# Two transformer layers with decayed attention and quantized feed-forward weights

A Trainium2 kernel in raw Bass for eight cores, and a series of changes to it. Each change is traced through the code, then its result is given.

The kernel is written as five instruction queues (`pe`, `dve`, `act`, `pool`, `sp`); `do` and `dma` return a semaphore token, and later calls list the tokens they must wait for. Layer 0 normalizes 16 chunks of 128 rows into `xnat`, transposes them by DMA into `XN`, projects values into `V`, and for each of four 512-token blocks forms masked scores in `P` and accumulates attention plus a 4-bit-rounded feed-forward. Layer 1 renormalizes the same chunks, overwrites `XN` and `V`, and adds a decayed linear attention whose residual goes to `res_d`. In the background, absolute sums of W1 and W2 give thresholds, and `quant` rewrites both as ternary fp8 in buffers that earlier stages have finished with. The last loop runs the second feed-forward; its first block uses plain products and later ones a seven-product block scheme, with PSUM banks handed round by `take` and `freed`.

## The inputs

The reference program's inputs, by name, type and shape, before any split over the cores:

~~~text
L0_attn_x: float32 [8, 2048, 1024]
L0_attn_Wq: float32 [1024, 1024]
L0_attn_Wk: float32 [1024, 1024]
L0_attn_Wv: float32 [1024, 1024]
L0_attn_Wo: float32 [1024, 1024]
L0_attn_Wd: float32 [1, 1024]
L0_attn_bd: float32 [1]
L0_attn_out_scale: float32 [1]
L0_ffn_kernel: float32 [1024, 1024]
L0_ffn_bias: float32 [1024]
L0_ffn_a: float32 [1024, 16]
L0_ffn_b: float32 [16, 1024]
L1_attn_W_write: float32 [1024, 1024]
L1_attn_W_read: float32 [1024, 1024]
L1_attn_decay: float32 []
L1_attn_log_alpha: float32 []
L1_ffn_W1: float32 [4096, 1024]
L1_ffn_b1: float32 [4096]
L1_ffn_W2: float32 [1024, 4096]
L1_ffn_b2: float32 [1024]
~~~

## The kernel

This version passes the check below.

~~~python
import numpy as np
import ml_dtypes
import concourse.bass as bass
import concourse.mybir as mybir
from concourse.bass_utils import run_bass_kernel_spmd
F32 = mybir.dt.float32
BF16 = mybir.dt.bfloat16
FP8 = mybir.dt.float8e4
AF = mybir.ActivationFunctionType
ALU = mybir.AluOpType
AX = mybir.AxisListType
D = 1024
T = 2048
NC8 = 8
NT = 4
TS = 512
NCH = 16
DFF = 4096
NF = 32
CH = 2064
PAD = 16
NEG = -1.0e30
MAGIC = 12582912.0
EPS_LN = 1.0e-5
EPS_BN = 1.0e-5
EPS_LD = 1.0e-8
S_RX, S_CT, S_B1, S_IN = 0, 16, 80, 112
S_N = 128
class Queue:
    def __init__(self, nc, ctx, name):
        cm = nc.semaphore("s_" + name)
        self.sem = cm.__enter__()
        ctx.append(cm)
        self.count = 0
        self.prog = []
    def do(self, fn, *after):
        self.count += 1
        self.prog.append((after, fn, self.sem, 1))
        return (self.sem, self.count)
    def quiet(self, fn, *after):
        self.prog.append((after, fn, None, 0))
    def emit(self, eng):
        seen = {}
        for after, fn, sem, inc in self.prog:
            for tok in after:
                if tok is None:
                    continue
                s, v = tok
                if seen.get(s.name, 0) < v:
                    seen[s.name] = v
                    eng.wait_ge(s, v)
            inst = fn(eng)
            if inst is not None and inc:
                inst.then_inc(sem, inc)
class Chan:
    def __init__(self, nc, ctx, name):
        cm = nc.semaphore("d_" + name)
        self.sem = cm.__enter__()
        ctx.append(cm)
        self.count = 0
    def dma(self, q, dst, src, *after, **kw):
        self.count += 16
        q.prog.append((after, lambda e: e.dma_start(dst, src, **kw), self.sem, 16))
        return (self.sem, self.count)
    def turn(self, q, dst, src, *after):
        self.count += 16
        q.prog.append((after, lambda e: e.dma_start_transpose(dst, src), self.sem, 16))
        return (self.sem, self.count)
def build_nc():
    nc = bass.Bass("TRN2", target_bir_lowering=False)
    ctx = []
    def din(name, shape, dt=F32):
        return nc.dram_tensor(name, shape, dt, kind="ExternalInput").ap()
    x_in = din("x", [T, D])
    Wq = din("Wq", [D, D])
    Wk = din("Wk", [D, D])
    Wv = din("Wv", [D, D])
    WoT = din("WoT", [D, D])
    Wd = din("Wd", [1, D])
    kern = din("kern", [D, D])
    b0_in = din("b0", [1, D])
    aT_in = din("aT", [16, D])
    bm_in = din("bm", [16, D])
    Ww = din("Ww", [D, D])
    WrT = din("WrT", [D, D])
    W1T = din("W1T", [D, DFF])
    W2T = din("W2T", [DFF, D])
    b2_in = din("b2", [1, D])
    small_in = din("small", [128, S_N])
    tabF = din("tabF", [128, 2048])
    negT = din("negT", [128, 1024], BF16)
    out = nc.dram_tensor("out", [T, D], F32, kind="ExternalOutput").ap()
    res_d = nc.dram_tensor("res_d", [T, D], F32, kind="Internal").ap()
    bnc = nc.dram_tensor("bnc", [1, 16], F32, kind="Internal").ap()
    def sb(name, shape, dt):
        cm = nc.sbuf_tensor(name, shape, dt)
        h = cm.__enter__()
        ctx.append(cm)
        return h
    def chan(name):
        return Chan(nc, ctx, name)
    XN = sb("XN", [128, NC8 * CH], BF16)
    V = sb("V", [128, NCH * 1024], BF16)
    R = [sb(f"R{k}", [128, 8192], BF16) for k in range(6)]
    P = sb("P", [128, NCH * 512], BF16)
    XR = sb("XR", [128, 4096], F32)
    MS = sb("MS", [128, 512], F32)
    CV = sb("CV", [128, 512], F32)
    b2r = sb("b2r", [128, 1024], F32)
    xnat = sb("xnat", [128, 2048], BF16)
    small = sb("smallS", [128, S_N], F32)
    col = sb("col", [128, 208], F32)
    A8 = sb("A8", [128, 1024], FP8)
    Rf = [r.ap().bitcast(F32) for r in R]
    R8 = [r.ap().bitcast(FP8) for r in R]
    PF = P.ap().bitcast(F32)
    mask = [Rf[0][:, 512 * k:512 * k + 512] for k in range(3)]
    Bc = Rf[0][:, 1536:2048]
    DT = Rf[0][:, 2048:2560]
    b0r = Rf[0][:, 2560:3584]
    NG = R[0][:, 7168:7680]
    A8b = sb("A8b", [128, 1024], FP8)
    A8s = [A8[:, :], A8b[:, :]]
    wdr = PF[:, 0:1024]
    wdp = [PF[:, 1024 * k:1024 * k + 1024] for k in range(1, 4)]
    aTs = xnat[0:16, 0:1024]
    bms = xnat[0:16, 1024:2048]
    g_sb = R[1][:, 0:4096]
    slot4 = [Rf[3][:, 1024 * k:1024 * k + 1024] for k in range(4)]
    slot4 += [Rf[4][:, 1024 * k:1024 * k + 1024] for k in range(4)]
    rbuf = [slot4[c % 6] for c in range(NCH)]
    st_slot = [slot4[6], slot4[7], Rf[1][:, 2048:3072], Rf[1][:, 3072:4096]]
    pb = []
    for k in range(8):
        cm = nc.psum_tensor(f"pb{k}", [128, 512], F32)
        pb.append(cm.__enter__())
        ctx.append(cm)
    pe = Queue(nc, ctx, "pe")
    dve = Queue(nc, ctx, "dve")
    act = Queue(nc, ctx, "act")
    pool = Queue(nc, ctx, "pool")
    sp = Queue(nc, ctx, "sp")
    ncol = [0]
    def cols(n=1):
        a = ncol[0]
        ncol[0] += n
        assert ncol[0] <= 208
        return col[:, a:a + n]
    c_eps, c_eld, c_mh = cols(), cols(), cols()
    st = [cols(12) for _ in range(2)]
    mv = [cols(2) for _ in range(3)]
    lnv = [cols() for _ in range(3)]
    rs = [cols() for _ in range(3)]
    r1 = [cols() for _ in range(3)]
    nm = [cols() for _ in range(3)]
    logit = cols(16)
    ldt = cols(16)
    ld = cols(16)
    wsum = small[:, S_CT:S_CT + 64]
    wmx = cols(5)
    wmr = cols()
    r0, s0 = cols(), cols()
    gs, gsr = cols(2), cols(2)
    thr, nthr = cols(2), cols(2)
    eg, gam, lg, alp = cols(), cols(), cols(), cols()
    rx = cols(16)
    osc = small[:, S_IN + 1:S_IN + 2]
    ldb_t = cols(16)
    def ps_ring():
        freed = [None] * 8
        nxt = [0]
        def take():
            b = nxt[0]
            nxt[0] = (b + 1) % 8
            return b
        return freed, take
    freed, take = ps_ring()
    def group(b, pairs, osl=None):
        n = len(pairs)
        tok = None
        for k, pr in enumerate(pairs):
            lhs, rhs = pr[0], pr[1]
            toks = list(pr[2:])
            if k == 0:
                toks += [freed[b]]
            o = pb[b][:, :] if osl is None else pb[b][:, 0:osl]
            fn = (lambda t, o=o, lhs=lhs, rhs=rhs, f=(k == 0), l=(k == n - 1):
                  t.matmul(o, lhs, rhs, start=f, stop=l))
            if k == n - 1:
                tok = pe.do(fn, *toks)
            else:
                pe.quiet(fn, *toks)
        return tok
    def xn(dc, t0, n):
        a = dc * CH + PAD + t0
        return XN[:, a:a + n]
    def xkey(dc, i):
        a = dc * CH + PAD - 1 + 128 * i
        return XN[:, a:a + 128]
    ch_c = [chan(f"c{k}") for k in range(9)]
    t_small = ch_c[0].dma(act, small[:, :], small_in)
    dve.quiet(lambda v: v.memset(c_eps, EPS_LN))
    dve.quiet(lambda v: v.memset(c_eld, EPS_LD))
    t_cst = dve.do(lambda v: v.memset(c_mh, -0.5))
    t_z = None
    for dc in range(NC8):
        t_z = dve.do(lambda v, dc=dc: v.memset(XN[:, dc * CH:dc * CH + PAD], 0.0))
    def rows(w, k, n=1):
        if n == 1:
            return bass.AP(w.tensor, k * 128 * D, [[D, 128], [1, D]])
        return bass.AP(w.tensor, k * 128 * D, [[D, 128], [128 * D, n], [1, D]])
    ch_v = [chan(f"wv{k}") for k in range(8)]
    ch_o = [chan(f"wo{k}") for k in range(8)]
    t_v, t_o = [], []
    for k in range(8):
        t_v.append(ch_v[k].dma(pool, R[0][:, k * 1024:(k + 1) * 1024], rows(Wv, k)))
        t_o.append(ch_o[k].dma(pool, R[1][:, k * 1024:(k + 1) * 1024], rows(WoT, k)))
    xr = [XR[:, 1024 * k:1024 * k + 1024] for k in range(4)]
    xna = [xnat[:, 0:1024], xnat[:, 1024:2048]]
    ch_x = [chan(f"x{k}") for k in range(4)]
    ch_ys = [chan(f"ys{k}") for k in range(6)]
    xr_free = [None] * 4
    nat_free = [()] * 2
    st_free = [None] * 2
    seq = [0]
    def ln_stats(buf, *after):
        n = seq[0]
        seq[0] += 1
        a, b = n % 2, n % 3
        ta = dve.do(lambda v: v.bn_stats(st[a][:, 0:6], buf[:, 0:512]), st_free[a], after[0])
        tb = dve.do(lambda v: v.bn_stats(st[a][:, 6:12], buf[:, 512:1024]), after[-1])
        tc = dve.do(lambda v: v.bn_aggr(mv[b], st[a]), ta, tb)
        st_free[a] = tc
        td = act.do(lambda s: s.activation(lnv[b], mv[b][:, 1:2], AF.Ln, bias=c_eps), tc, t_cst)
        te = act.do(lambda s: s.activation(rs[b], lnv[b], AF.Exp, scale=-0.5), td)
        return n, b, tc, te
    def ln_norm(h, buf):
        n, b, tc, te = h
        o = xna[n % 2]
        tok = dve.do(lambda v: v.tensor_scalar(o, buf, mv[b][:, 0:1], rs[b], ALU.subtract, ALU.mult),
                     te, *nat_free[n % 2])
        return tok
    XN3 = XN.ap().rearrange("p (a c) -> p a c", a=NC8)
    ch_tr = [chan(f"tr{k}") for k in range(2)]
    def ln_turn(h, tok, c):
        a = h[0] % 2
        xn_tok[c] = ch_tr[a].turn(sp, XN3[:, :, PAD + 128 * c:PAD + 128 * c + 128], xna[a], tok, t_z)
        nat_free[a] = (xn_tok[c],)
    Wvo = R[2]
    def ev_act_scale(o, b, scale, tok, *after):
        t = act.do(lambda s: s.activation(o, pb[b][:, :], AF.Copy, scale=scale), tok, *after)
        freed[b] = t
        return t
    def ev_act(o, b, tok, *after, n=512):
        t = act.do(lambda s: s.copy(o, pb[b][:, 0:n]), tok, *after)
        freed[b] = t
        return t
    banks = [take() for _ in range(8)]
    vo_done = [None] * 8
    for k in range(8):
        for dc in range(8):
            fn = (lambda t, k=k, dc=dc: t.matmul(
                pb[banks[dc]][:, :], R[0][:, k * 1024 + dc * 128:k * 1024 + (dc + 1) * 128],
                R[1][:, k * 1024:k * 1024 + 512], start=(k == 0), stop=(k == 7)))
            if k == 7:
                vo_done[dc] = pe.do(fn, t_v[k], t_o[k])
            else:
                pe.quiet(fn, t_v[k], t_o[k])
    wvo_tok = [None] * 16
    for dc in range(8):
        wvo_tok[2 * dc] = ev_act_scale(Wvo[:, dc * 1024:dc * 1024 + 512], banks[dc], osc, vo_done[dc], t_small)
    def vo_second(dc):
        b = take()
        tok = group(b, [(R[0][:, k * 1024 + dc * 128:k * 1024 + (dc + 1) * 128],
                         R[1][:, k * 1024 + 512:k * 1024 + 1024]) for k in range(8)])
        wvo_tok[2 * dc + 1] = ev_act_scale(Wvo[:, dc * 1024 + 512:dc * 1024 + 1024], b, osc, tok)
        return tok
    xn_tok = [None] * NCH
    h0 = [None] * NCH
    nrm = [None] * NCH
    lgt = [None] * NCH
    x_tok = [None] * NCH
    wd_tok = [None]
    wd_p = [None] * NCH
    def x_load(c):
        gate = t_o[6] if c == 0 else None
        x_tok[c] = ch_x[c % 4].dma(sp, xr[c % 4], bass.AP(x_in.tensor, c * 128 * D, [[D, 128], [1, D]]),
                                   xr_free[c % 4], gate)
    def ln0_a(c):
        h0[c] = ln_stats(xr[c % 4], x_tok[c])
    def ln0_b(c):
        nrm[c] = ln_norm(h0[c], xr[c % 4])
        xr_free[c % 4] = nrm[c]
        ln_turn(h0[c], nrm[c], c)
        o = xna[h0[c][0] % 2]
        wd_p[c] = pool.do(lambda g: g.tensor_tensor(wdp[c % 3], o, wdr, ALU.mult),
                          wd_tok[0], nrm[c], lgt[c - 3] if c > 2 else None)
        nat_free[h0[c][0] % 2] += (wd_p[c],)
        if c + 4 < NCH:
            x_load(c + 4)
    def ln0_c(c):
        lgt[c] = act.do(lambda s: s.activation(wdp[c % 3], wdp[c % 3], AF.Copy,
                                               accum_out=logit[:, c:c + 1]), wd_p[c])
    for c in range(4):
        x_load(c)
    wd_tok[0] = ch_c[2].dma(sp, wdr, bass.AP(Wd.tensor, 0, [[0, 128], [1, D]]))
    ch_w = [chan(f"w{k}") for k in range(8)]
    t_ww, t_wr, t_q, t_k = [], [], [], []
    for k in range(2):
        t_ww.append(ch_w[k].dma(pool, R[3][:, k * 4096:(k + 1) * 4096], rows(Ww, 4 * k, 4), x_tok[3]))
        t_wr.append(ch_w[2 + k].dma(pool, R[4][:, k * 4096:(k + 1) * 4096], rows(WrT, 4 * k, 4)))
    t_vo2 = None
    for dc in range(8):
        t_vo2 = vo_second(dc)
        if dc == 1:
            ln0_a(0)
        if dc == 2:
            ln0_a(1)
            ln0_b(0)
        if dc == 3:
            ln0_a(2)
            ln0_b(1)
        if dc == 6:
            ln0_a(3)
            ln0_b(2)
    vtok = [[None, None] for _ in range(NCH)]
    def vproj(c, W, wt):
        for hf in range(2):
            b = take()
            prs = []
            for dc in range(NC8):
                prs.append((xn(dc, 128 * c, 128), W[:, dc * 1024 + hf * 512:dc * 1024 + hf * 512 + 512],
                            wt[2 * dc + hf]) + ((xn_tok[c],) if dc == 0 else ()))
            tok = group(b, prs)
            vtok[c][hf] = ev_act(V[:, c * 1024 + hf * 512:c * 1024 + hf * 512 + 512], b, tok)
        return tok
    for c in range(NCH):
        ln0_c(c)
        if c + 4 < NCH:
            ln0_a(c + 4)
        if c + 3 < NCH:
            ln0_b(c + 3)
        t_vp = vproj(c, Wvo, wvo_tok)
        if c in (4, 6):
            k = c // 2 - 2
            t_q.append(ch_w[4 + k].dma(pool, R[0][:, k * 4096:(k + 1) * 4096], rows(Wq, 4 * k, 4), t_vo2))
            t_k.append(ch_w[6 + k].dma(pool, R[1][:, k * 4096:(k + 1) * 4096], rows(Wk, 4 * k, 4)))
    t_a = ch_c[4].dma(pool, aTs, aT_in, *nat_free[0])
    t_b = ch_c[5].dma(pool, bms, bm_in, *nat_free[1])
    t1 = act.do(lambda s: s.activation(eg, small[:, S_IN + 2:S_IN + 3], AF.Exp, scale=-1.0), t_small)
    t_al = act.do(lambda s: s.activation(alp, small[:, S_IN + 3:S_IN + 4], AF.Exp))
    t1 = dve.do(lambda v: v.tensor_scalar_add(gam, eg, 1.0), t1)
    t1 = dve.do(lambda v: v.reciprocal(gam, gam), t1)
    t_lg = act.do(lambda s: s.activation(lg, gam, AF.Ln), t1)
    t_rx = act.do(lambda s: s.activation(rx, small[:, S_RX:S_RX + 16], AF.Exp, scale=lg), t_lg)
    t1 = dve.do(lambda v: v.tensor_scalar(ldt, logit, small[:, S_IN:S_IN + 1], None, ALU.add), lgt[15])
    t1 = act.do(lambda s: s.activation(ldt, ldt, AF.Exp, scale=-1.0), t1)
    t1 = dve.do(lambda v: v.tensor_scalar_add(ldt, ldt, 1.0), t1)
    t1 = dve.do(lambda v: v.reciprocal(ldt, ldt), t1)
    t_ld = act.do(lambda s: s.activation(ld, ldt, AF.Ln, bias=c_eld), t1, t_cst)
    t_ldb = [None] * NT
    ldb_c = [ldb_t, logit, ldt]
    def ldb(j, i):
        return ldb_c[j][:, i:i + 1]
    for j in range(3):
        t_ldb[j] = dve.do(lambda v, j=j: v.tensor_tensor(
            ldb_c[j], ld, small[:, S_CT + 16 * j:S_CT + 16 * j + 16], ALU.mult), t_ld, t_small)
    Wp = XR.ap().bitcast(BF16)
    wp_tok = [None] * 16
    for dc in range(8):
        for hf in range(2):
            b = take()
            t_wm = group(b, [(R[3][:, k * 1024 + dc * 128:k * 1024 + (dc + 1) * 128],
                              R[4][:, k * 1024 + hf * 512:k * 1024 + hf * 512 + 512],
                              t_ww[k // 4], t_wr[k // 4]) for k in range(8)])
            wp_tok[2 * dc + hf] = ev_act_scale(
                Wp[:, dc * 1024 + hf * 512:dc * 1024 + hf * 512 + 512], b, alp, t_wm, t_al, *nrm[12:])
    G = R[5]
    g_tok = [None] * 16
    t_gm = None
    for dc in range(8):
        for hf in range(2):
            b = take()
            t_gm = group(b, [(R[0][:, k * 1024 + dc * 128:k * 1024 + (dc + 1) * 128],
                              R[1][:, k * 1024 + hf * 512:k * 1024 + hf * 512 + 512],
                              t_q[k // 4], t_k[k // 4]) for k in range(8)])
            g_tok[2 * dc + hf] = ev_act_scale(
                G[:, dc * 1024 + hf * 512:dc * 1024 + hf * 512 + 512], b, 1.0 / 32.0, t_gm)
    kqf = [Rf[3][:, 0:2048], Rf[3][:, 2048:4096], Rf[4][:, 0:2048], Rf[4][:, 2048:4096]]
    ch_kn = [chan(f"kn{k}") for k in range(4)]
    ch_t = [chan(f"t{k}") for k in range(3)]
    ngm = A8.ap().bitcast(BF16)
    t_b2 = ch_c[3].dma(sp, b2r[:, :], bass.AP(b2_in.tensor, 0, [[0, 128], [1, D]]))
    t_m1 = ch_c[6].dma(sp, MS[:, :], tabF[:, 1024:1536])
    t_c1 = ch_c[7].dma(sp, CV[:, :], tabF[:, 1536:2048])
    t_n1 = ch_c[8].dma(sp, ngm, negT[:, 512:1024])
    t_kn = []
    for k in range(4):
        t_kn.append(ch_kn[k].dma(sp, kqf[k], rows(kern, 2 * k, 2), t_wm))
    t_tab = ch_t[0].dma(sp, Rf[0][:, 1536:2560], tabF[:, 0:1024], t_gm)
    t_ng = ch_t[1].dma(sp, NG, negT[:, 0:512])
    t_b0 = ch_t[2].dma(sp, b0r, bass.AP(b0_in.tensor, 0, [[0, 128], [1, D]]))
    for k in range(4):
        t1 = dve.do(lambda v, k=k: v.reduce_max(wmx[:, k:k + 1], kqf[k], axis=AX.X,
                                                apply_absolute_value=True), t_kn[k])
    t1 = dve.do(lambda v: v.reduce_max(wmx[:, 4:5], wmx[:, 0:4], axis=AX.X), t1)
    t1 = pool.do(lambda g: g.tensor_reduce(wmr[0:1, :], wmx[:, 4:5], axis=AX.C, op=ALU.max), t1)
    ch_bn = chan("bn")
    t1 = ch_bn.dma(pool, bnc[0:1, 0:1], wmr[0:1, :], t1)
    t1 = ch_bn.dma(pool, wmr, bass.AP(bnc.tensor, 0, [[0, 128], [1, 1]]), t1)
    t1 = dve.do(lambda v: v.tensor_scalar_mul(s0, wmr, 1.0 / 7.0), t1)
    t_r0 = dve.do(lambda v: v.reciprocal(r0, s0), t1)
    t_kq = []
    for k in range(4):
        t1 = dve.do(lambda v, k=k: v.tensor_scalar(kqf[k], kqf[k], r0, MAGIC, ALU.mult, ALU.add), t_r0)
        t_kq.append(dve.do(lambda v, k=k: v.tensor_scalar(kqf[k], kqf[k], -MAGIC, s0, ALU.add, ALU.mult), t1))
    Wf = R[2]
    wf_tok = [None] * 16
    def lora(dc, hf):
        b = take()
        tok = pe.do(lambda t: t.matmul(pb[b][:, :], aTs[:, dc * 128:(dc + 1) * 128],
                                       bms[:, hf * 512:hf * 512 + 512], start=True, stop=True),
                    t_a, t_b, freed[b])
        nat_free[0] = nat_free[1] = (tok,)
        src = kqf[dc // 2][:, (dc % 2) * 1024 + hf * 512:(dc % 2) * 1024 + hf * 512 + 512]
        t = dve.do(lambda v: v.tensor_tensor(Wf[:, dc * 1024 + hf * 512:dc * 1024 + hf * 512 + 512],
                                             pb[b][:, :], src, ALU.add), tok, t_kq[dc // 2], t_vp)
        freed[b] = t
        wf_tok[2 * dc + hf] = t
    gt = [None] * 8
    def gproj(j):
        for ec in range(8):
            b = take()
            prs = [(G[:, dc * 1024 + ec * 128:dc * 1024 + (ec + 1) * 128], xn(dc, TS * j, TS),
                    g_tok[2 * dc + ec // 4]) for dc in range(8)]
            prs[0] = prs[0] + tuple(xn_tok[4 * j:4 * j + 4])
            tok = group(b, prs)
            gt[ec] = ev_act(g_sb[:, ec * 512:(ec + 1) * 512], b, tok, t_gm)
            yield ec, tok
    ch_st = [chan(f"st{k}") for k in range(4)]
    st_used = [None] * 4
    st_n = [0]
    st_land = [None] * 64
    def stat_load(u):
        k = u % 4
        if u < 32:
            dc, q = divmod(u, 4)
            src = bass.AP(W1T.tensor, 128 * dc * DFF + q * 1024, [[DFF, 128], [1, 1024]])
        else:
            src = rows(W2T, u - 32)
        fr = st_used[k] if u >= 4 else wf_tok[15]
        st_land[u] = ch_st[k].dma(sp, st_slot[k], src, fr)
    def stat_unit(n=1):
        for _ in range(n):
            u = st_n[0]
            if u >= 64:
                return
            st_n[0] += 1
            k = u % 4
            st_used[k] = act.do(lambda s, k=k, u=u: s.activation(
                st_slot[k], st_slot[k], AF.Abs, accum_out=wsum[:, u:u + 1]), st_land[u], t_ldb[2])
            if u + 4 < 64:
                stat_load(u + 4)
    t_thr = [None]
    ch_bt = chan("bt")
    def thr_sums():
        dve.quiet(lambda v: v.reduce_sum(gs[:, 0:1], wsum[:, 0:32], axis=AX.X), st_used[3])
        tb = dve.do(lambda v: v.reduce_sum(gs[:, 1:2], wsum[:, 32:64], axis=AX.X))
        t1 = pool.do(lambda g: g.tensor_reduce(gsr[0:1, :], gs, axis=AX.C, op=ALU.add), tb)
        t1 = ch_bt.dma(sp, bnc[0:1, 2:4], gsr[0:1, :], t1)
        t_thr[0] = ch_bt.dma(sp, gsr, bass.AP(bnc.tensor, 2, [[0, 128], [1, 2]]), t1)
    def thr_scale():
        t1 = pool.do(lambda g: g.tensor_scalar(gsr, gsr, 1.0 / (DFF * D), EPS_BN, ALU.mult, ALU.add), t_thr[0])
        pool.quiet(lambda g: g.tensor_scalar(thr, gsr, 0.5, None, ALU.mult), t1)
        t_thr[0] = pool.do(lambda g: g.tensor_scalar(nthr, gsr, -0.5, None, ALU.mult))
    mk_free = [None] * 3
    mk_tok = {}
    p_tok = [None] * NCH
    sgrp = [(j, i) for j in range(NT) for i in range(4 * j, NCH)]
    def mask_make(n):
        if n >= len(sgrp):
            return
        j, i = sgrp[n]
        k = i - 4 * j
        m = n % 3
        if k < 4:
            w = 128 * (k + 1)
            u0 = 384 - 128 * k
            t1 = dve.do(lambda v: v.scalar_tensor_tensor(
                mask[m][:, 0:w], DT[:, u0:u0 + w], ld[:, i:i + 1], NG[:, u0:u0 + w], ALU.mult, ALU.add),
                t_ld, t_tab, t_ng, mk_free[m])
            mk_tok[n] = act.do(lambda s: s.activation(mask[m][:, 0:w], mask[m][:, 0:w], AF.Exp), t1)
        else:
            mk_tok[n] = act.do(lambda s: s.activation(
                mask[m], Bc, AF.Exp, bias=ldb(j, i), scale=ld[:, i:i + 1]), t_ldb[j], t_tab, mk_free[m])
    def scores0(j):
        for i in range(4 * j, NCH):
            n = sgrp.index((j, i))
            k = i - 4 * j
            w = 128 * (k + 1) if k < 4 else 512
            m = n % 3
            b = take()
            tok = group(b, [(xn(ec, 128 * i, 128), g_sb[:, ec * 512:ec * 512 + w], gt[ec], xn_tok[i])
                            for ec in range(8)], osl=w)
            mask_make(n + 2)
            t3 = dve.do(lambda v, i=i, b=b, m=m, w=w: v.tensor_tensor(
                P[:, i * 512:i * 512 + w], pb[b][:, 0:w], mask[m][:, 0:w], ALU.mult), tok, mk_tok[n])
            mk_free[m] = t3
            freed[b] = t3
            p_tok[i] = t3
            yield k
    xb_tok = [None] * NCH
    xl_tok = [None] * NCH
    y_tok = [None] * NCH
    b2_tok = [None] * NCH
    ch_xp = [chan(f"xp{k}") for k in range(6)]
    def resid_load(c):
        fr = wf_tok[15] if c < 6 else y_tok[c - 6]
        xl_tok[c] = ch_xp[c % 6].dma(pool, rbuf[c], bass.AP(x_in.tensor, c * 128 * D, [[D, 128], [1, D]]), fr)
    def resid_bias(c):
        xb_tok[c] = pool.do(lambda g: g.tensor_add(rbuf[c], rbuf[c], b0r), xl_tok[c], t_b0)
    def out0(c):
        bs = [take(), take()]
        m = c % 4
        n_s = NCH - c
        seqs = []
        for hf in range(2):
            for d in range(8):
                seqs.append((hf, xn(d, 128 * c, 128), Wf[:, d * 1024 + hf * 512:d * 1024 + hf * 512 + 512],
                             (wf_tok[2 * d + hf],)))
            for i in range(c, NCH):
                seqs.append((hf, P[:, i * 512 + 128 * m:i * 512 + 128 * m + 128],
                             V[:, i * 1024 + hf * 512:i * 1024 + hf * 512 + 512], (p_tok[i], vtok[i][hf])))
        tot = 8 + n_s
        cnt = [0, 0]
        toks = [None, None]
        for hf, lhs, rhs, af in seqs:
            f, l = cnt[hf] == 0, cnt[hf] == tot - 1
            cnt[hf] += 1
            af = af + ((freed[bs[hf]],) if f else ())
            fn = (lambda t, hf=hf, lhs=lhs, rhs=rhs, f=f, l=l:
                  t.matmul(pb[bs[hf]][:, :], lhs, rhs, start=f, stop=l))
            if l:
                toks[hf] = pe.do(fn, *af)
            else:
                pe.quiet(fn, *af)
        buf = rbuf[c]
        te = []
        for hf in range(2):
            t = dve.do(lambda v, hf=hf: v.tensor_tensor(
                buf[:, hf * 512:hf * 512 + 512], pb[bs[hf]][:, :], buf[:, hf * 512:hf * 512 + 512], ALU.add),
                toks[hf], xb_tok[c])
            freed[bs[hf]] = t
            te.append(t)
        h = ln_stats(buf, te[0], te[1])
        b = h[1]
        ta = dve.do(lambda v: v.tensor_scalar_add(r1[b], rs[b], 1.0), h[3])
        tb = dve.do(lambda v: v.tensor_scalar(nm[b], mv[b][:, 0:1], rs[b], -1.0, ALU.mult, ALU.mult))
        tn = ln_norm(h, buf)
        tr = act.do(lambda s: s.activation(buf, buf, AF.Identity, bias=nm[b], scale=r1[b]), tn, tb)
        b2_tok[c] = pool.do(lambda g: g.tensor_add(buf, buf, b2r[:, :]), tr, t_b2)
        ln_turn(h, tn, c)
        return toks[1]
    def scores1(j):
        for i in range(4 * j + 4):
            k = i - 4 * j
            off = 128 * k if k > 0 else 0
            n = TS - off
            b = take()
            prs = [(xkey(ec, i), xn(ec, TS * j + off, n)) for ec in range(8)]
            prs[0] = prs[0] + (xn_tok[i], t_z) + tuple(xn_tok[4 * j:4 * j + 4])
            tok = group(b, prs, osl=n)
            a = i * 512
            if k >= 0:
                t = dve.do(lambda v, b=b, a=a, off=off, n=n: v.tensor_tensor(
                    P[:, a + off:a + 512], pb[b][:, 0:n], MS[:, 0:n], ALU.mult), tok, t_ms)
            else:
                t = dve.do(lambda v, b=b, a=a, k=k: v.scalar_tensor_tensor(
                    P[:, a:a + 512], pb[b][:, :], rx[:, -k - 1:-k], CV[:, :], ALU.mult, ALU.mult),
                    tok, t_rx, t_cv)
            freed[b] = t
            p_tok[i] = t
            yield i
    def pv1(c):
        m = c % 4
        buf = rbuf[c]
        for hf in range(2):
            b = take()
            tok = group(b, [(P[:, i * 512 + 128 * m:i * 512 + 128 * m + 128],
                             V[:, i * 1024 + hf * 512:i * 1024 + hf * 512 + 512], p_tok[i], vtok[i][hf])
                            for i in range(c + 1)])
            t = dve.do(lambda v, hf=hf, b=b: v.tensor_tensor(
                buf[:, hf * 512:hf * 512 + 512], pb[b][:, :], buf[:, hf * 512:hf * 512 + 512], ALU.add),
                tok, b2_tok[c])
            freed[b] = t
        y_tok[c] = ch_ys[c % 6].dma(pool, bass.AP(res_d.tensor, c * 128 * D, [[D, 128], [1, D]]), buf, t)
    xrs = [XR[:, 1024 * k:1024 * k + 1024] for k in range(4)]
    stage = st_slot + xrs
    ch_g = [chan(f"g{k}") for k in range(8)]
    stage_free = [None] * 8
    order = [0, 1, 2, 3] * 8 + [0, 1, 4, 5, 6, 7] * 6
    q_n = [0]
    q_a = [None, None]
    w1_tok = [None] * 4
    w2_tok = [None] * NF
    def w1q(fb, dc, f0, n):
        a = (fb % 2) * 8192 + dc * 1024 + f0
        return R8[5 if fb < 2 else 2][:, a:a + n]
    def w2q(fc, c0, n):
        a = (fc % 16) * 1024 + c0
        return R8[fc // 16][:, a:a + n]
    def quant_unit(*after):
        u = q_n[0]
        if u >= 64:
            return
        q_n[0] += 1
        s = order[u]
        if u < 32:
            fb, dc = divmod(u, 8)
            src = bass.AP(W1T.tensor, 128 * dc * DFF + fb * 1024, [[DFF, 128], [1, 1024]])
            dst = w1q(fb, dc, 0, 1024)
            e = 0
        else:
            fc = u - 32
            src = rows(W2T, fc)
            dst = w2q(fc, 0, 1024)
            e = 1
        t = ch_g[s].dma(sp, stage[s], src, stage_free[s])
        a = u % 2
        ta = dve.do(lambda v: v.tensor_scalar(A8s[a], stage[s], nthr[:, e:e + 1], None, ALU.is_lt, saturate=False),
                    t, q_a[a], t_thr[0])
        return (u, s, a, e, dst, ta)
    def quant_land(hq, *after):
        u, s, a, e, dst, ta = hq
        tb = dve.do(lambda v: v.scalar_tensor_tensor(
            dst, stage[s], thr[:, e:e + 1], A8s[a], ALU.is_gt, ALU.subtract, saturate=False), ta, *after)
        q_a[a] = tb
        stage_free[s] = tb
        if u < 32:
            w1_tok[u // 8] = tb
        else:
            w2_tok[u - 32] = tb
    q_open = []
    def quant(n, *after):
        for _ in range(n):
            hq = quant_unit()
            if hq is not None:
                q_open.append(hq)
            while len(q_open) > (1 if hq is not None else 0):
                quant_land(q_open.pop(0), *after)
    t_o0 = [None] * NCH
    mask_make(0)
    mask_make(1)
    for ec, t_g in gproj(0):
        pass
    t1 = dve.do(lambda v: v.scalar_tensor_tensor(MS[:, :], MS[:, :], lg, ngm, ALU.mult, ALU.add),
                t_lg, t_m1, t_n1)
    t_ms = act.do(lambda s: s.activation(MS[:, :], MS[:, :], AF.Exp), t1)
    t_cv = act.do(lambda s: s.activation(CV[:, :], CV[:, :], AF.Exp, scale=lg), t_c1)
    for j in range(NT):
        for k in scores0(j):
            if j == 0 and 6 <= k < 14:
                lora(k - 6, 0)
                lora(k - 6, 1)
            if j > 0 and k % 2 == 1:
                stat_unit()
        if j == 0:
            for u in range(4):
                stat_load(u)
            for c in range(6):
                resid_load(c)
            for c in range(4):
                resid_bias(c)
        for m in range(4):
            c = 4 * j + m
            t_o0[c] = out0(c)
            if m == 0 and j > 0 and j < 3:
                resid_load(c + 4)
                resid_load(c + 5)
            if m == 2 and j < 3:
                resid_bias(4 * j + 4)
                resid_bias(4 * j + 5)
            stat_unit(3)
            if c == 9:
                thr_sums()
        if j + 1 < NT:
            for ec, t_g in gproj(j + 1):
                if ec % 2 == 1:
                    stat_unit()
        if j == 2:
            thr_scale()
            for k in range(4):
                stage_free[k] = st_used[k]
        t_v1 = None
        for m in range(4):
            t_v1 = vproj(4 * j + m, Wp, wp_tok)
            stat_unit()
            if j == 2:
                quant(1, t_g)
            if j == 3:
                quant(1 + m // 2, t_o0[15])
        for i in scores1(j):
            if i % 2 == 1:
                stat_unit()
                if j == 2:
                    quant(1, t_g)
                if j == 3:
                    for k in range(4):
                        stage_free[4 + k] = stage_free[4 + k] or t_v1
                    quant(1, t_o0[15])
        for m in range(4):
            c = 4 * j + m
            pv1(c)
            stat_unit()
            if j == 2:
                quant(1, t_g)
            if j == 3:
                quant(3, t_o0[15])
            if m in (1, 2) and j < 3:
                resid_load(c + 5)
            if m == 3 and j < 3:
                resid_bias(4 * j + 6)
                resid_bias(4 * j + 7)
    def hid(fc):
        return V[:, fc * 512:fc * 512 + 512]
    h_tok = [None] * NF
    def ffn1(j, fc):
        fb, f0 = fc // 8, (fc % 8) * 128
        b = take()
        prs = [(w1q(fb, dc, f0, 128), xn(dc, TS * j, TS)) for dc in range(8)]
        prs[0] = prs[0] + (w1_tok[fb],)
        tok = group(b, prs)
        t = act.do(lambda s: s.activation(hid(fc), pb[b][:, :], AF.Relu,
                                          bias=small[:, S_B1 + fc:S_B1 + fc + 1]), tok)
        freed[b] = t
        h_tok[fc] = t
    r_tok = [None] * NCH
    ch_out = [[chan(f"out{k}{h}") for h in range(2)] for k in range(6)]
    ch_yl = [chan(f"yl{k}") for k in range(6)]
    out_tok = [()] * NCH
    def res_load(c):
        fr = out_tok[c - 6] if c >= 6 else y_tok[10:]
        r_tok[c] = ch_yl[c % 6].dma(sp, rbuf[c], bass.AP(res_d.tensor, c * 128 * D, [[D, 128], [1, D]]),
                                    y_tok[c], *fr)
    def store(c, hf, tok):
        out_tok[c] += (ch_out[c % 6][hf].dma(
            sp, bass.AP(out.tensor, c * 128 * D + 512 * hf, [[D, 128], [1, 512]]),
            rbuf[c][:, 512 * hf:512 * hf + 512], tok),)
    def out1(c):
        m = c % 4
        buf = rbuf[c]
        for hf in range(2):
            b = take()
            tok = group(b, [(hid(fc)[:, 128 * m:128 * m + 128], w2q(fc, hf * 512, 512),
                             h_tok[fc], w2_tok[fc]) for fc in range(NF)])
            t = dve.do(lambda v, hf=hf, b=b: v.tensor_tensor(
                buf[:, hf * 512:hf * 512 + 512], pb[b][:, :], buf[:, hf * 512:hf * 512 + 512], ALU.add),
                tok, r_tok[c])
            freed[b] = t
            store(c, hf, t)
        return tok
    XR8 = XR.ap().bitcast(FP8)
    w2lo = R8[0].rearrange("p (a c) -> p a c", a=16)
    w2hi = R8[1].rearrange("p (a c) -> p a c", a=16)
    def halves(q):
        f = slice(4 * q, 4 * q + 4)
        return {"11": w2lo[:, f, 0:512], "12": w2lo[:, f, 512:1024],
                "21": w2hi[:, f, 0:512], "22": w2hi[:, f, 512:1024]}
    sums = {"12+22": XR8[:, 0:8192], "21+11": XR8[:, 8192:16384], "11-22": R8[4][:, 8192:16384]}
    s_tok = {}
    def w2_sum(name, q, *after):
        h = halves(q)
        if name in sums:
            dst = sums[name].rearrange("p (a c) -> p a c", a=16)[:, 4 * q:4 * q + 4, :]
        else:
            dst = h["12" if name == "11+12" else "21"]
        a, op, b = h[name[0:2]], name[2], h[name[3:5]]
        s_tok[name, q] = dve.do(lambda v: v.tensor_tensor(
            dst, a, b, ALU.add if op == "+" else ALU.subtract, saturate=False), w2_tok[31], *after)
    def w2_blk(name, f):
        if name in sums:
            return sums[name][:, f * 512:f * 512 + 512], s_tok[name, f // 4]
        if name == "11":
            return w2q(f, 0, 512), None
        if name == "11+12":
            return w2q(f, 512, 512), s_tok[name, f // 4]
        if name == "22":
            return w2q(16 + f, 512, 512), None
        return w2q(16 + f, 0, 512), s_tok[name, f // 4]
    Hv = V.ap().rearrange("p (a c) -> p a c", a=NF)
    dbuf = {"5": P[:, 0:2048], "2": P[:, 2048:4096], "1": P[:, 4096:6144], "6": P[:, 6144:8192],
            "7": xnat[:, :]}
    d_free = {k: None for k in dbuf}
    d_tok = {}
    def diff(k, m):
        t1, t2 = slice(128 * m, 128 * m + 128), slice(128 * m + 128, 128 * m + 256)
        lo, hi = slice(0, 16), slice(16, 32)
        x, y = {"5": ((lo, t1), (hi, t1)), "2": ((lo, t2), (hi, t2)), "1": ((lo, t1), (hi, t2)),
                "6": ((lo, t2), (lo, t1)), "7": ((hi, t1), (hi, t2))}[k]
        dst = dbuf[k].rearrange("p (a c) -> p a c", a=16)
        d_tok[k] = dve.do(lambda v: v.tensor_tensor(dst, Hv[:, x[0], x[1]], Hv[:, y[0], y[1]], ALU.subtract),
                          h_tok[15] if k == "6" else h_tok[31], d_free[k])
    def pair(c):
        m = c % 4
        r = {"11": rbuf[c][:, 0:512], "12": rbuf[c][:, 512:1024],
             "21": rbuf[c + 1][:, 0:512], "22": rbuf[c + 1][:, 512:1024]}
        done = {"11": r_tok[c], "12": r_tok[c], "21": r_tok[c + 1], "22": r_tok[c + 1]}
        def product(k, name):
            prs = []
            for f in range(16):
                blk, bt = w2_blk(name, f)
                if k == "3":
                    prs.append((hid(f)[:, 128 * m:128 * m + 128], blk, h_tok[f], bt))
                elif k == "4":
                    prs.append((hid(16 + f)[:, 128 * m + 128:128 * m + 256], blk, h_tok[16 + f], bt))
                else:
                    prs.append((dbuf[k][:, f * 128:f * 128 + 128], blk, d_tok[k], bt))
            b = take()
            tok = group(b, prs)
            if k in dbuf:
                d_free[k] = tok
            return b, tok
        def gather(bt, *parts):
            b, tok = bt
            for blk, op in parts:
                done[blk] = dve.do(lambda v, blk=blk, op=op: v.tensor_tensor(
                    r[blk], r[blk] if op == ALU.subtract else pb[b][:, :],
                    pb[b][:, :] if op == ALU.subtract else r[blk], op), tok, done[blk])
            freed[b] = done[parts[-1][0]]
        add, sub = ALU.add, ALU.subtract
        if m == 0:
            for k in "52167":
                diff(k, m)
        gather(product("3", "12+22"), ("12", add), ("22", add))
        gather(product("4", "21+11"), ("21", add), ("11", add))
        gather(product("5", "22"), ("11", add), ("12", sub))
        store(c, 1, done["12"])
        if m == 0:
            diff("5", 2)
        gather(product("2", "11"), ("21", add), ("22", sub))
        store(c + 1, 0, done["21"])
        if m == 0:
            diff("2", 2)
        gather(product("1", "11-22"), ("11", add), ("22", add))
        if m == 0:
            diff("1", 2)
        gather(product("6", "11+12"), ("22", add))
        store(c + 1, 1, done["22"])
        if m == 0:
            diff("6", 2)
        gather(product("7", "21+22"), ("11", add))
        store(c, 0, done["11"])
        if m == 0:
            diff("7", 2)
    first3 = [(n, q) for n in ("12+22", "21+11", "11-22") for q in range(4)]
    t_f2 = None
    for j in range(NT):
        for fc in range(NF):
            ffn1(j, fc)
            if j == 0 and fc == 0:
                quant(25)
                for c in range(6):
                    res_load(c)
            if j == 1 and fc == 0:
                for n in ("11+12", "21+22"):
                    for q in range(4):
                        w2_sum(n, q, t_f2, s_tok["12+22", q], s_tok["21+11", q])
        if j == 0:
            for m in range(4):
                t_f2 = out1(m)
                for n, q in first3[3 * m:3 * m + 3]:
                    w2_sum(n, q)
                res_load(m + 6)
        else:
            for u in range(2):
                c = 4 * j + 2 * u
                pair(c)
                for k in range(2):
                    if c + k + 6 < NCH:
                        res_load(c + k + 6)
    sp.prog.append((tuple(t for o in out_tok[10:] for t in o), lambda e: None, None, 0))
    with nc.Block() as blk:
        @blk.tensor
        def _(t):
            pe.emit(t)
        @blk.vector
        def _(v):
            dve.emit(v)
        @blk.scalar
        def _(s):
            act.emit(s)
        @blk.gpsimd
        def _(g):
            pool.emit(g)
        @blk.sync
        def _(s):
            sp.emit(s)
    for cm in reversed(ctx):
        cm.__exit__(None, None, None)
    return nc
def _tables():
    f = np.float32
    p = np.arange(128)[:, None]
    u = np.arange(512)[None, :]
    tab = np.empty((128, 2048), dtype=f)
    tab[:, 0:512] = p - u
    tab[:, 512:1024] = np.maximum(p - (u - 384) - 1, 0)
    tab[:, 1024:1536] = np.maximum(u - 1 - p, 0)
    tab[:, 1536:2048] = u + 0 * p
    neg = np.empty((128, 1024), dtype=f)
    neg[:, 0:512] = np.where(p - (u - 384) - 1 >= 0, 0.0, NEG)
    neg[:, 512:1024] = np.where(u > p, 0.0, NEG)
    small = np.zeros((128, S_N), dtype=f)
    for m in range(16):
        small[:, S_RX + m] = 128 * (m + 1) - 1 - np.arange(128)
    for j in range(4):
        for i in range(16):
            small[:, S_CT + 16 * j + i] = 128 * i - 512 * j - 1
    return tab, neg.astype(ml_dtypes.bfloat16), small
def kernel(L0_attn_x, L0_attn_Wq, L0_attn_Wk, L0_attn_Wv, L0_attn_Wo,
           L0_attn_Wd, L0_attn_bd, L0_attn_out_scale, L0_ffn_kernel,
           L0_ffn_bias, L0_ffn_a, L0_ffn_b, L1_attn_W_write, L1_attn_W_read,
           L1_attn_decay, L1_attn_log_alpha, L1_ffn_W1, L1_ffn_b1, L1_ffn_W2,
           L1_ffn_b2):
    f = np.float32
    def c(x):
        return np.ascontiguousarray(np.asarray(x, dtype=f))
    x = c(L0_attn_x)
    tab, neg, small = _tables()
    small[:, S_B1:S_B1 + 32] = np.asarray(L1_ffn_b1, dtype=f).reshape(32, 128).T
    for k, v in enumerate((L0_attn_bd, L0_attn_out_scale, L1_attn_decay, L1_attn_log_alpha)):
        small[:, S_IN + k] = np.asarray(v, dtype=f).reshape(-1)[0]
    shared = {
        "Wq": c(L0_attn_Wq),
        "Wk": c(L0_attn_Wk),
        "Wv": c(L0_attn_Wv),
        "WoT": c(np.asarray(L0_attn_Wo).T),
        "Wd": c(np.asarray(L0_attn_Wd).reshape(1, D)),
        "kern": c(L0_ffn_kernel),
        "b0": c(np.asarray(L0_ffn_bias).reshape(1, D)),
        "aT": c(np.asarray(L0_ffn_a).T),
        "bm": c(L0_ffn_b),
        "Ww": c(L1_attn_W_write),
        "WrT": c(np.asarray(L1_attn_W_read).T),
        "W1T": c(np.asarray(L1_ffn_W1).T),
        "W2T": c(np.asarray(L1_ffn_W2).T),
        "b2": c(np.asarray(L1_ffn_b2).reshape(1, D)),
        "small": small,
        "tabF": tab,
        "negT": neg,
    }
    n = x.shape[0]
    in_maps = []
    for ci in range(n):
        m = dict(shared)
        m["x"] = np.ascontiguousarray(x[ci])
        in_maps.append(m)
    nc = build_nc()
    res = run_bass_kernel_spmd(nc, in_maps, core_ids=list(range(n)))
    out = np.stack([np.asarray(r["out"]) for r in res.results], axis=0)
    return out.astype(np.float32)
~~~

## The check

Each version is built for the chip and then run in the instruction-level simulator with its race detector on. The run must end, and the outputs must be finite and agree with the reference within bounds. A version can fail by a data race (a PSUM bank conflict among them), a semaphore race, a deadlock, NaN or inf, wrong values, a read of memory that it has not written, or a refusal by the build. The simulator fills memory that was never written with NaN and refuses most reads of bytes that still belong to an earlier tile.

## Change 1, to the kernel above

~~~diff
--- before.py
+++ after.py
@@ -89,6 +89,7 @@
     small_in = din("small", [128, S_N])
     tabF = din("tabF", [128, 2048])
     negT = din("negT", [128, 1024], BF16)
+    ident_in = din("ident", [128, 128], BF16)
     out = nc.dram_tensor("out", [T, D], F32, kind="ExternalOutput").ap()
     res_d = nc.dram_tensor("res_d", [T, D], F32, kind="Internal").ap()
     bnc = nc.dram_tensor("bnc", [1, 16], F32, kind="Internal").ap()
@@ -104,6 +105,7 @@
     R = [sb(f"R{k}", [128, 8192], BF16) for k in range(6)]
     P = sb("P", [128, NCH * 512], BF16)
     XR = sb("XR", [128, 4096], F32)
+    ident = sb("identS", [128, 128], BF16)
     MS = sb("MS", [128, 512], F32)
     CV = sb("CV", [128, 512], F32)
     b2r = sb("b2r", [128, 1024], F32)
@@ -122,7 +124,7 @@
     A8b = sb("A8b", [128, 1024], FP8)
     A8s = [A8[:, :], A8b[:, :]]
     wdr = PF[:, 0:1024]
-    wdp = [PF[:, 1024 * k:1024 * k + 1024] for k in range(1, 4)]
+    wdj = P[:, 6144:7168]
     aTs = xnat[0:16, 0:1024]
     bms = xnat[0:16, 1024:2048]
     g_sb = R[1][:, 0:4096]
@@ -135,6 +137,7 @@
         cm = nc.psum_tensor(f"pb{k}", [128, 512], F32)
         pb.append(cm.__enter__())
         ctx.append(cm)
+    pbB = [b.ap().bitcast(BF16) for b in pb]
     pe = Queue(nc, ctx, "pe")
     dve = Queue(nc, ctx, "dve")
     act = Queue(nc, ctx, "act")
@@ -281,7 +284,6 @@
     lgt = [None] * NCH
     x_tok = [None] * NCH
     wd_tok = [None]
-    wd_p = [None] * NCH
     def x_load(c):
         gate = t_o[6] if c == 0 else None
         x_tok[c] = ch_x[c % 4].dma(sp, xr[c % 4], bass.AP(x_in.tensor, c * 128 * D, [[D, 128], [1, D]]),
@@ -293,14 +295,12 @@
         xr_free[c % 4] = nrm[c]
         ln_turn(h0[c], nrm[c], c)
         o = xna[h0[c][0] % 2]
-        wd_p[c] = pool.do(lambda g: g.tensor_tensor(wdp[c % 3], o, wdr, ALU.mult),
-                          wd_tok[0], nrm[c], lgt[c - 3] if c > 2 else None)
-        nat_free[h0[c][0] % 2] += (wd_p[c],)
+        lgt[c] = dve.do(lambda v: v.scalar_tensor_tensor(
+            wdj, o, 1.0, wdr, ALU.mult, ALU.mult, accum_out=logit[:, c:c + 1]),
+            wd_tok[0], nrm[c], lgt[c - 1] if c else None)
+        nat_free[h0[c][0] % 2] += (lgt[c],)
         if c + 4 < NCH:
             x_load(c + 4)
-    def ln0_c(c):
-        lgt[c] = act.do(lambda s: s.activation(wdp[c % 3], wdp[c % 3], AF.Copy,
-                                               accum_out=logit[:, c:c + 1]), wd_p[c])
     for c in range(4):
         x_load(c)
     wd_tok[0] = ch_c[2].dma(sp, wdr, bass.AP(Wd.tensor, 0, [[0, 128], [1, D]]))
@@ -335,16 +335,14 @@
             vtok[c][hf] = ev_act(V[:, c * 1024 + hf * 512:c * 1024 + hf * 512 + 512], b, tok)
         return tok
     for c in range(NCH):
-        ln0_c(c)
         if c + 4 < NCH:
             ln0_a(c + 4)
         if c + 3 < NCH:
             ln0_b(c + 3)
         t_vp = vproj(c, Wvo, wvo_tok)
-        if c in (4, 6):
-            k = c // 2 - 2
-            t_q.append(ch_w[4 + k].dma(pool, R[0][:, k * 4096:(k + 1) * 4096], rows(Wq, 4 * k, 4), t_vo2))
-            t_k.append(ch_w[6 + k].dma(pool, R[1][:, k * 4096:(k + 1) * 4096], rows(Wk, 4 * k, 4)))
+    for k in range(2):
+        t_q.append(ch_w[4 + k].dma(pool, R[0][:, k * 4096:(k + 1) * 4096], rows(Wq, 4 * k, 4), t_vo2))
+        t_k.append(ch_w[6 + k].dma(pool, R[1][:, k * 4096:(k + 1) * 4096], rows(Wk, 4 * k, 4)))
     t_a = ch_c[4].dma(pool, aTs, aT_in, *nat_free[0])
     t_b = ch_c[5].dma(pool, bms, bm_in, *nat_free[1])
     t1 = act.do(lambda s: s.activation(eg, small[:, S_IN + 2:S_IN + 3], AF.Exp, scale=-1.0), t_small)
~~~

The Wd product and its row sum move from a pool multiply plus an act accumulate to one dve `scalar_tensor_tensor` writing `wdj`, the Wq and Wk loads move after the chunk loop, and an `ident` input and buffer are declared. Two things are to be checked: whether every reader of `logit` and every rewriter of `xnat` is ordered after `lgt`, and whether nothing reads `ident` while `in_maps` omits it.

`ln0_b` runs for 16 chunks, and each run's `scalar_tensor_tensor` fills `logit[:, c:c + 1]` through `accum_out` and returns `lgt[c]`. The `ldt` instruction reads all 16 columns on the same engine and waits `lgt[15]`, the last of those counts. The Trainium skill's page "VectorE: DVE Perf Modes" says a same-engine read without a semaphore can be stale; this wait covers it. `ldb_c[1]` rewrites `logit` only after `t_ld`, which descends from `ldt`. For `xnat`, `ln_turn` stores the transpose token and `nat_free[h0[c][0] % 2] += (lgt[c],)` adds the dve read. `ln_norm` two chunks later waits on both, and `t_a` and `t_b` wait on the pairs of chunks 14 and 15.

`ident_in` and `ident` are declared and given to no instruction as an operand. The buffer raises SBUF use by 256 to 212,800 bytes per partition, within the usable space of about 208 KiB.

`wdj` is columns 6144 to 7167 of `P`, clear of `wdr` in 0 to 2047. The moved loads still stand behind `t_vo2`, the last PE read of Wv and WoT in `R[0]` and `R[1]`: the first load waits on it and the others follow on the same queue.

Verdict: it passes the check.

Result: the version passed the check.

## Change 2, on top of change 1

~~~diff
--- before.py
+++ after.py
@@ -61,10 +61,6 @@
     def dma(self, q, dst, src, *after, **kw):
         self.count += 16
         q.prog.append((after, lambda e: e.dma_start(dst, src, **kw), self.sem, 16))
-        return (self.sem, self.count)
-    def turn(self, q, dst, src, *after):
-        self.count += 16
-        q.prog.append((after, lambda e: e.dma_start_transpose(dst, src), self.sem, 16))
         return (self.sem, self.count)
 def build_nc():
     nc = bass.Bass("TRN2", target_bir_lowering=False)
@@ -178,7 +174,7 @@
             return b
         return freed, take
     freed, take = ps_ring()
-    def group(b, pairs, osl=None):
+    def group(b, pairs, osl=None, before=None, firsts=None):
         n = len(pairs)
         tok = None
         for k, pr in enumerate(pairs):
@@ -202,6 +198,7 @@
         return XN[:, a:a + 128]
     ch_c = [chan(f"c{k}") for k in range(9)]
     t_small = ch_c[0].dma(act, small[:, :], small_in)
+    t_ident = ch_c[1].dma(act, ident[:, :], ident_in)
     dve.quiet(lambda v: v.memset(c_eps, EPS_LN))
     dve.quiet(lambda v: v.memset(c_eld, EPS_LD))
     t_cst = dve.do(lambda v: v.memset(c_mh, -0.5))
@@ -243,12 +240,30 @@
         tok = dve.do(lambda v: v.tensor_scalar(o, buf, mv[b][:, 0:1], rs[b], ALU.subtract, ALU.mult),
                      te, *nat_free[n % 2])
         return tok
+    def ln_turn(h, tok):
+        n = h[0]
+        o = xna[n % 2]
+        b = take()
+        t = None
+        for dc in range(NC8):
+            fn = (lambda p, dc=dc: p.transpose(pbB[b][:, dc * 128:(dc + 1) * 128],
+                                               o[:, dc * 128:(dc + 1) * 128], ident[:, :]))
+            if dc == 0:
+                pe.quiet(fn, tok, freed[b], t_ident)
+            elif dc < 7:
+                pe.quiet(fn)
+            else:
+                t = pe.do(fn)
+        nat_free[n % 2] = (t,)
+        return b, t
     XN3 = XN.ap().rearrange("p (a c) -> p a c", a=NC8)
-    ch_tr = [chan(f"tr{k}") for k in range(2)]
-    def ln_turn(h, tok, c):
-        a = h[0] % 2
-        xn_tok[c] = ch_tr[a].turn(sp, XN3[:, :, PAD + 128 * c:PAD + 128 * c + 128], xna[a], tok, t_z)
-        nat_free[a] = (xn_tok[c],)
+    def ln_land(bt, c, eng):
+        b, t = bt
+        tok = eng.do(lambda v: (v.copy if eng is act else v.tensor_copy)(
+            XN3[:, :, PAD + 128 * c:PAD + 128 * c + 128],
+            pbB[b].rearrange("p (a c) -> p a c", a=NC8)), t, t_z)
+        freed[b] = tok
+        return tok
     Wvo = R[2]
     def ev_act_scale(o, b, scale, tok, *after):
         t = act.do(lambda s: s.activation(o, pb[b][:, :], AF.Copy, scale=scale), tok, *after)
@@ -293,14 +308,16 @@
     def ln0_b(c):
         nrm[c] = ln_norm(h0[c], xr[c % 4])
         xr_free[c % 4] = nrm[c]
-        ln_turn(h0[c], nrm[c], c)
         o = xna[h0[c][0] % 2]
         lgt[c] = dve.do(lambda v: v.scalar_tensor_tensor(
             wdj, o, 1.0, wdr, ALU.mult, ALU.mult, accum_out=logit[:, c:c + 1]),
             wd_tok[0], nrm[c], lgt[c - 1] if c else None)
-        nat_free[h0[c][0] % 2] += (lgt[c],)
         if c + 4 < NCH:
             x_load(c + 4)
+    def ln0_c(c):
+        bt = ln_turn(h0[c], nrm[c])
+        nat_free[h0[c][0] % 2] += (lgt[c],)
+        xn_tok[c] = ln_land(bt, c, act)
     for c in range(4):
         x_load(c)
     wd_tok[0] = ch_c[2].dma(sp, wdr, bass.AP(Wd.tensor, 0, [[0, 128], [1, D]]))
@@ -320,9 +337,12 @@
         if dc == 3:
             ln0_a(2)
             ln0_b(1)
+        if dc == 5:
+            ln0_c(0)
         if dc == 6:
             ln0_a(3)
             ln0_b(2)
+    ln0_c(1)
     vtok = [[None, None] for _ in range(NCH)]
     def vproj(c, W, wt):
         for hf in range(2):
@@ -339,6 +359,8 @@
             ln0_a(c + 4)
         if c + 3 < NCH:
             ln0_b(c + 3)
+        if c + 2 < NCH:
+            ln0_c(c + 2)
         t_vp = vproj(c, Wvo, wvo_tok)
     for k in range(2):
         t_q.append(ch_w[4 + k].dma(pool, R[0][:, k * 4096:(k + 1) * 4096], rows(Wq, 4 * k, 4), t_vo2))
@@ -517,6 +539,7 @@
         xl_tok[c] = ch_xp[c % 6].dma(pool, rbuf[c], bass.AP(x_in.tensor, c * 128 * D, [[D, 128], [1, D]]), fr)
     def resid_bias(c):
         xb_tok[c] = pool.do(lambda g: g.tensor_add(rbuf[c], rbuf[c], b0r), xl_tok[c], t_b0)
+    ln1_open = []
     def out0(c):
         bs = [take(), take()]
         m = c % 4
@@ -557,8 +580,12 @@
         tn = ln_norm(h, buf)
         tr = act.do(lambda s: s.activation(buf, buf, AF.Identity, bias=nm[b], scale=r1[b]), tn, tb)
         b2_tok[c] = pool.do(lambda g: g.tensor_add(buf, buf, b2r[:, :]), tr, t_b2)
-        ln_turn(h, tn, c)
+        ln1_open.append((c, h, tn))
         return toks[1]
+    def turn1():
+        c, h, tn = ln1_open.pop(0)
+        bt = ln_turn(h, tn)
+        xn_tok[c] = ln_land(bt, c, act if c == 15 else dve)
     def scores1(j):
         for i in range(4 * j + 4):
             k = i - 4 * j
@@ -672,6 +699,8 @@
         for m in range(4):
             c = 4 * j + m
             t_o0[c] = out0(c)
+            if m > 0:
+                turn1()
             if m == 0 and j > 0 and j < 3:
                 resid_load(c + 4)
                 resid_load(c + 5)
@@ -685,12 +714,15 @@
             for ec, t_g in gproj(j + 1):
                 if ec % 2 == 1:
                     stat_unit()
+            turn1()
         if j == 2:
             thr_scale()
             for k in range(4):
                 stage_free[k] = st_used[k]
         t_v1 = None
         for m in range(4):
+            if j == 3 and m == 2:
+                turn1()
             t_v1 = vproj(4 * j + m, Wp, wp_tok)
             stat_unit()
             if j == 2:
@@ -946,6 +978,7 @@
         "small": small,
         "tabF": tab,
         "negT": neg,
+        "ident": np.eye(128, dtype=f).astype(ml_dtypes.bfloat16),
     }
     n = x.shape[0]
     in_maps = []
~~~

The DMA transposes of the normalized chunks are replaced by PE transposes against `ident` into PSUM, copied into `XN` by act or dve, and issued later than the norm. Two things are to be checked: whether `ln_norm` finds in `nat_free` every reader of the `xna` half it overwrites, and whether `turn1` renews `xn_tok[c]` before `vproj` and `scores1` capture it.

`ln_turn` stores the eighth transpose's token in `nat_free[n % 2]`, and `ln0_c` appends `lgt[c]`, the dve read. Trip c calls `ln0_b(c + 3)`, which reuses the half of chunk c + 1, whose `ln0_c` ran one trip earlier; `ln0_b(2)` and `ln0_b(3)` follow `ln0_c(0)` and `ln0_c(1)`. In layer 1, `out0(0)` and `out0(1)` wait on the last `lora` token. From `out0(2)` on, `turn1` has already popped chunk c - 2, so its transposes, the only readers there, are in the tuple.

For j < 3, `if m > 0` pops chunks 4j to 4j + 2, and the call after `gproj` pops 4j + 3, all before `vproj` and `scores1`. At j == 3, chunk 15 is popped at m == 2, ahead of `vproj` for 14 and 15 and of `scores1(3)`.

Eight 128-column bf16 transposes fill 2048 bytes, one PSUM bank. The first waits `freed[b]` and `t_ident`, and `ln_land` waits on the last before copying and renews `freed[b]`.

Verdict: it passes the check.

Result: the version passed the check.

## Change 3, on top of change 1

~~~diff
--- before.py
+++ after.py
@@ -202,6 +202,7 @@
         return XN[:, a:a + 128]
     ch_c = [chan(f"c{k}") for k in range(9)]
     t_small = ch_c[0].dma(act, small[:, :], small_in)
+    t_ident = ch_c[1].dma(act, ident[:, :], ident_in)
     dve.quiet(lambda v: v.memset(c_eps, EPS_LN))
     dve.quiet(lambda v: v.memset(c_eld, EPS_LD))
     t_cst = dve.do(lambda v: v.memset(c_mh, -0.5))
@@ -293,14 +294,15 @@
     def ln0_b(c):
         nrm[c] = ln_norm(h0[c], xr[c % 4])
         xr_free[c % 4] = nrm[c]
-        ln_turn(h0[c], nrm[c], c)
         o = xna[h0[c][0] % 2]
         lgt[c] = dve.do(lambda v: v.scalar_tensor_tensor(
             wdj, o, 1.0, wdr, ALU.mult, ALU.mult, accum_out=logit[:, c:c + 1]),
             wd_tok[0], nrm[c], lgt[c - 1] if c else None)
-        nat_free[h0[c][0] % 2] += (lgt[c],)
         if c + 4 < NCH:
             x_load(c + 4)
+    def ln0_c(c):
+        ln_turn(h0[c], nrm[c], c)
+        nat_free[h0[c][0] % 2] += (lgt[c],)
     for c in range(4):
         x_load(c)
     wd_tok[0] = ch_c[2].dma(sp, wdr, bass.AP(Wd.tensor, 0, [[0, 128], [1, D]]))
@@ -320,9 +322,12 @@
         if dc == 3:
             ln0_a(2)
             ln0_b(1)
+        if dc == 5:
+            ln0_c(0)
         if dc == 6:
             ln0_a(3)
             ln0_b(2)
+    ln0_c(1)
     vtok = [[None, None] for _ in range(NCH)]
     def vproj(c, W, wt):
         for hf in range(2):
@@ -339,6 +344,8 @@
             ln0_a(c + 4)
         if c + 3 < NCH:
             ln0_b(c + 3)
+        if c + 2 < NCH:
+            ln0_c(c + 2)
         t_vp = vproj(c, Wvo, wvo_tok)
     for k in range(2):
         t_q.append(ch_w[4 + k].dma(pool, R[0][:, k * 4096:(k + 1) * 4096], rows(Wq, 4 * k, 4), t_vo2))
@@ -517,6 +524,7 @@
         xl_tok[c] = ch_xp[c % 6].dma(pool, rbuf[c], bass.AP(x_in.tensor, c * 128 * D, [[D, 128], [1, D]]), fr)
     def resid_bias(c):
         xb_tok[c] = pool.do(lambda g: g.tensor_add(rbuf[c], rbuf[c], b0r), xl_tok[c], t_b0)
+    ln1_open = []
     def out0(c):
         bs = [take(), take()]
         m = c % 4
@@ -557,8 +565,11 @@
         tn = ln_norm(h, buf)
         tr = act.do(lambda s: s.activation(buf, buf, AF.Identity, bias=nm[b], scale=r1[b]), tn, tb)
         b2_tok[c] = pool.do(lambda g: g.tensor_add(buf, buf, b2r[:, :]), tr, t_b2)
+        ln1_open.append((c, h, tn))
+        return toks[1]
+    def turn1():
+        c, h, tn = ln1_open.pop(0)
         ln_turn(h, tn, c)
-        return toks[1]
     def scores1(j):
         for i in range(4 * j + 4):
             k = i - 4 * j
@@ -672,6 +683,8 @@
         for m in range(4):
             c = 4 * j + m
             t_o0[c] = out0(c)
+            if m > 0:
+                turn1()
             if m == 0 and j > 0 and j < 3:
                 resid_load(c + 4)
                 resid_load(c + 5)
@@ -685,12 +698,15 @@
             for ec, t_g in gproj(j + 1):
                 if ec % 2 == 1:
                     stat_unit()
+            turn1()
         if j == 2:
             thr_scale()
             for k in range(4):
                 stage_free[k] = st_used[k]
         t_v1 = None
         for m in range(4):
+            if j == 3 and m == 2:
+                turn1()
             t_v1 = vproj(4 * j + m, Wp, wp_tok)
             stat_unit()
             if j == 2:
@@ -946,6 +962,7 @@
         "small": small,
         "tabF": tab,
         "negT": neg,
+        "ident": np.eye(128, dtype=f).astype(ml_dtypes.bfloat16),
     }
     n = x.shape[0]
     in_maps = []
~~~

The DMA transposes stay but are issued later, through `ln0_c` and `turn1`, and `ident` is now supplied by the host and loaded on act. Two things are to be checked: whether no transpose on `sp` sits behind a wait that needs that same transpose, and whether `nat_free` holds both the transpose and any `lgt` read before `ln_norm` overwrites that `xna` half.

On `sp`, `x_load(7)` waits `nrm[3]`, and that norm waits on the transpose of chunk 1, which `ln0_c(1)` queues before `ln0_b(3)` runs. Every wait likewise names a token that an earlier call returned, and each queue emits in call order, so no circle forms. For `xnat`, `ln0_c` stores the transpose token and appends `lgt[c]` one trip before `ln0_b` reuses that half. In layer 1, `out0(0)` and `out0(1)` wait on the last `lora` token, and from `out0(2)` on, `turn1` has already popped chunk c - 2. Both places hold.

The new line `t_ident = ch_c[1].dma(act, ident[:, :], ident_in)` raises `d_c1` by 16. Its token is passed to nothing: the transposes are still `dma_start_transpose`, waiting on `tok, t_z`. Waiting on `t_small` cannot stand in, since that is `d_c0`, the semaphore of the DMA queued before this one. The closing `sp` entry waits on `out_tok[10:]`.

So 16 increments of `d_c1` meet zero waits and the program ends unordered after them. A chip's outputs would not be harmed, as nothing reads `ident`.

Verdict: it fails with a semaphore race.

Result: the version failed with a semaphore race.

~~~text
SemaphoreRace: The program ends on core 0 but no engine of the core is ordered after these semaphore increments. Wait for each on core 0 before the program ends (a plain Pool drain also waits for Pool's own DMAs):
  semaphore $106 d_c1: Activation (I-6487) (incremented it to 16)
~~~

## Change 4, to the kernel above

~~~diff
--- before.py
+++ after.py
@@ -320,9 +320,12 @@
         if dc == 3:
             ln0_a(2)
             ln0_b(1)
+        if dc == 5:
+            ln0_c(0)
         if dc == 6:
             ln0_a(3)
             ln0_b(2)
+    ln0_c(1)
     vtok = [[None, None] for _ in range(NCH)]
     def vproj(c, W, wt):
         for hf in range(2):
@@ -335,7 +338,6 @@
             vtok[c][hf] = ev_act(V[:, c * 1024 + hf * 512:c * 1024 + hf * 512 + 512], b, tok)
         return tok
     for c in range(NCH):
-        ln0_c(c)
         if c + 4 < NCH:
             ln0_a(c + 4)
         if c + 3 < NCH:
~~~

Calls `ln0_c(0)` and `ln0_c(1)` are placed in and just after the `vo_second` loop, and the `ln0_c(c)` call is taken out of the chunk loop. Two things are to be checked: whether each `wdp` buffer's reuse in `ln0_b` waits on a recorded `lgt[c - 3]`, and whether all sixteen columns of `logit` are written before `ldt` is computed from them.

In `ln0_b` the pool multiply into `wdp[c % 3]` waits on `lgt[c - 3] if c > 2 else None`. The two remaining `ln0_c` calls fill `lgt[0]` and `lgt[1]`, so chunks 3 and 4 wait on real tokens. For chunks 5 to 15 the list entries `lgt[2]` to `lgt[12]` are still `None`, and `emit` skips `None`. Pool overwrites products that act was never asked to sum; with that read gone there is no race with act on `wdp`, but the row sums are lost.

`logit` is `cols(16)`, a 16-column slice of `col`, and at this stage only `ln0_c` writes it, through `accum_out=logit[:, c:c + 1]`. Two calls write columns 0 and 1; the other 14 columns, 56 bytes per partition, stay unwritten.

The dve instruction `v.tensor_scalar(ldt, logit, small[:, S_IN:S_IN + 1], None, ALU.add)` then reads all 16 columns. Its token `lgt[15]` is `None`, so it does not wait either. Two columns are valid and 14 are memory never written, so the read of `col` breaks there.

Verdict: it reads memory that it has not written, or goes out of bounds.

Result: the version read memory that it had not written, or went out of bounds.

~~~text
RuntimeError: Attempt to read data for sbuf tensor col (id: 21) accessed memory that's partially uninitialized
~~~
